# A change to a kernel

A Trainium2 kernel in Tile. Each change is traced through the code before it is run; then its result is given, and at the end why.

## The inputs

The reference program's inputs, by name, type and shape:

~~~text
L0_attn_x: float32 [8, 512, 256]
L0_attn_qkv_w: float32 [768, 256]
L0_attn_qkv_b: float32 [768]
L0_attn_w1w: float32 [64, 256]
L0_attn_w2w: float32 [64, 256]
L0_attn_r1w: float32 [64, 256]
L0_attn_r2w: float32 [64, 256]
L0_attn_memv_w: float32 [256, 256]
L0_attn_memv_b: float32 [256]
L0_attn_memg_w: float32 [16, 256]
L0_attn_memg_b: float32 [16]
L0_attn_mem_scale: float32 [16]
L0_attn_iter_mix: float32 []
L0_attn_out_w: float32 [256, 256]
L0_attn_out_b: float32 [256]
L0_attn_decay_logits: float32 [16]
L0_ffn_w1: float32 [4, 256, 1024]
L0_ffn_b1: float32 [4, 1024]
L0_ffn_w2: float32 [4, 1024, 256]
L0_ffn_b2: float32 [4, 256]
L0_ffn_wr: float32 [256, 4]
L0_ffn_br: float32 [4]
~~~

## The kernel

This version passes the check below. Parts that the changes do not touch are left out, as marked.

~~~python
from contextlib import ExitStack
import concourse.bass as bass
import concourse.tile as tile
from concourse import mybir
from concourse._compat import with_exitstack
from concourse.bass_types import dram_disjoint_views
from concourse.masks import make_identity
F32 = mybir.dt.float32
F32R = mybir.dt.float32r
BF16 = mybir.dt.bfloat16
I32 = mybir.dt.int32
AF = mybir.ActivationFunctionType
ALU = mybir.AluOpType
AX = mybir.AxisListType
PSUM = bass.MemoryType.PSUM
DRAM = bass.MemoryType.DRAM
P = 128
B, T, D, H, DH = 8, 512, 256, 16, 16
NC = T // P
KD = D // P
E, HID = 4, 1024
KH = HID // P
NL = 6
# ... lines 24 to 28 left out
NST = 4
ROW = 3 * DH
MAXROW = P - 2
VW = 32
GT = 256
ZONE = B * T + GT
# ... lines 35 to 41 stand in the diff
R_G, R_S, R_R, R_A, R_N = 0, 16, 32, 36, 37
L_W1, L_R1, L_W2, L_R2, L_G, L_U, L_N = 0, 96, 192, 288, 384, 400, 496
def f32(ap):
    return ap.bitcast(F32)
@with_exitstack
def tile_plucker_attention_moe(
    ctx: ExitStack,
    tc: tile.TileContext,
    x: bass.AP,
    wqk: bass.AP,
    wv: bass.AP,
    wm: bass.AP,
    wl: bass.AP,
    wo: bass.AP,
    qkb: bass.AP,
# ... lines 57 to 68 left out
):
    nc = tc.nc
    ET = mybir.EngineType
    keep = ctx.enter_context(tc.tile_pool(name="keep", bufs=1))
# ... lines 73 to 76 left out
    dram = ctx.enter_context(tc.tile_pool(name="dram", bufs=1, space=DRAM))
    lists = nc.dram_tensor("lists", (IDLE + GT, RW), F32, kind="Internal").ap()
    ways = dram_disjoint_views(lists, 2 * B * NC + E + 1)
    acc = nc.dram_tensor("acc", (B * T + GT, D), F32, kind="Internal").ap()
    bgd = dram.tile([E, P, 2, KH], F32, name="bgd")
# ... lines 82 to 86 left out
    with ExitStack() as sa:
        cons = sa.enter_context(tc.tile_pool(name="cons", bufs=1))
        sp_ = ExitStack()
        early = sp_.enter_context(tc.tile_pool(name="early", bufs=1, side="right"))
        px = sa.enter_context(tc.tile_pool(name="px", bufs=4))
        q1 = sa.enter_context(tc.tile_pool(name="q1", bufs=1))
        q2 = sa.enter_context(tc.tile_pool(name="q2", bufs=2))
# ... lines 94 to 101 left out
        ps_s = sa.enter_context(tc.tile_pool(name="ps_s", bufs=2, space=PSUM))
        ps_t = sa.enter_context(tc.tile_pool(name="ps_t", bufs=2, space=PSUM))
        ps_o = sa.enter_context(tc.tile_pool(name="ps_o", bufs=1, space=PSUM))
        def mm(name):
            return ps_mm.tile([P, 512], F32, tag="mm", name=name)
        xs = {}
        su = ExitStack()
        p1 = p2 = su.enter_context(tc.tile_pool(name="su", bufs=2, side="right"))
        def load_x(b):
            xs[b] = px.tile([P, NC, RW], F32, tag="x", name=f"x{b}")
            nc.sync.dma_start(
                out=xs[b][:, :, :D], in_=x[b * T : (b + 1) * T, :].rearrange("(c p) d -> p c d", p=P)
            )
        def by_rows(src):
            return src.rearrange("(k p) m -> p k m", p=P)
        def split_weight(src, n, name, eng, st=None, pool=early):
# ... lines 118 to 139 left out
        wps = mm("wps")
# ... lines 141 to 149 left out
        wo_s = split_weight(None, D, "wo", nc.vector, wof, cons)
        wr_sb = cons.tile([P, KD, E], F32, name="wr_sb")
        nc.sync.dma_start(out=wr_sb, in_=wr.rearrange("(k p) m -> p k m", p=P))
        b1g = keep.tile([P, E, 2, KH], F32, name="b1g")
        nc.sync.dma_start(out=b1g[:, :, 0, :], in_=b1.rearrange("p (e k) -> p e k", e=E))
# ... lines 155 to 160 stand in the diff
        causal = cons.tile([P, T], BF16, name="causal")
        nc.gpsimd.memset(causal, 0.0)
        nc.gpsimd.affine_select(
            out=causal[:, T - P :],
            in_=causal[:, T - P :],
            compare_op=ALU.is_ge,
            fill=-BIG,
            base=0,
            pattern=[[-1, P]],
            channel_multiplier=1,
# ... lines 171 to 179 stand in the diff
            base=0,
# ... lines 181 to 188 stand in the diff
        nc.gpsimd.memset(lower, 0.0)
        for e in range(1, E):
            nc.gpsimd.memset(lower[:, e, 0:e], 1.0)
        at_ = (tops, tops, mid, mid)
# ... lines 193 to 197 left out
        vps = [at_[2 * i].tile([P, NC, H, VW], F32, name=f"vp{i}") for i in range(2)]
# ... lines 199 to 201 left out
        mbr = early.tile([2, D], F32R, name="mbr")
        mbs = p1.tile([1, 2, D], F32R, name="mbs")
# ... lines 204 to 236 left out
        base = cons.tile([H, 2], F32, name="base")
# ... lines 238 to 244 left out
        for i in range(2):
# ... lines 246 to 259 left out
            for c in range(NC):
                at = (i * NC + c) * H
# ... lines 262 to 265 left out
        def three(ps, lhs, rhs, more=False):
# ... lines 267 to 276 left out
        p1, p2 = q1, q2
        e1 = sp_.enter_context(tc.tile_pool(name="e1", bufs=1, side="right"))
        e2 = sp_.enter_context(tc.tile_pool(name="e2", bufs=2, side="right"))
        pm = sp_.enter_context(tc.tile_pool(name="pm", bufs=4, side="right"))
        mems, scrs, xsps, vals = {}, {}, {}, {}
        def stack(b, g):
            at = (4 * b + g) % NST
# ... lines 284 to 300 left out
        def chain(fs, n=1):
            def one(i):
                fs[i]()
                if i + 1 < len(fs):
                    later(lambda: one(i + 1), n)
            later(lambda: one(0), n)
        def project(b):
            xb = xs[b][:, :, :D]
            xsp = xsps[b] = e1.tile([P, 2, KD, T], F32R, tag="xsp", name=f"xsp{b}")
            for cc in range(NC // 2):
# ... lines 311 to 317 left out
                def post(cc=cc, tp=tp):
                    cols = slice(cc * 2 * P, (cc + 1) * 2 * P)
                    tpv = tp.rearrange("p (k t) -> p k t", k=KD)
                    nc.scalar.copy(xsp[:, 0, :, cols], tpv)
                    def rest():
                        nc.vector.tensor_tensor(
                            xsp[:, 1, :, cols], tpv, f32(xsp[:, 0, :, cols]), ALU.subtract
                        )
                    return rest
                yield post
            for half in range(2):
                for m in (half, 2 + half):
# ... lines 330 to 335 left out
                    def post(m=m, ps=ps):
                        sp = e2.tile([P, 2, T], F32R, tag="qksp", name=f"qksp{b}_{m}")
                        bias = qkb_sb[:, m : m + 1]
                        nc.scalar.activation(sp[:, 0, :], ps, AF.Identity, bias=bias)
                        nc.scalar.activation(f32(sp[:, 1, :]), ps, AF.Identity, bias=bias)
                        scr = scrs[b, m] = dr.tile(
                            [8, ROW, T], F32, tag=f"scr{m}", name=f"scr{b}_{m}"
                        )
                        def rest():
                            nc.gpsimd.tensor_tensor(
                                sp[:, 1, :], f32(sp[:, 1, :]), f32(sp[:, 0, :]), ALU.subtract
                            )
                            for i, a in enumerate((0, 0, 1) if m < 2 else (0, 1, 0)):
                                nc.sync.dma_start(
                                    out=scr[:, i * DH : (i + 1) * DH, :], in_=f32(sp[:, a, :])
                                )
                        return rest
                    yield post
        def lines(b):
            xsp = xsps[b]
            pl = e1.tile([P, NC, L_N], F32, tag="pl", name=f"pl{b}")
            for c in range(NC):
# ... lines 358 to 363 left out
                def post(c=c, ps=ps):
                    nc.scalar.copy(pl[:, c, L_R1:], ps[:, : L_N - L_R1])
                    if c < NC - 1:
                        return
                    nc.gpsimd.memset(pl[0:1, 0, L_W1:L_R1], 0.0)
                    nc.sync.dma_start(
                        out=pl[1:P, :, L_W1:L_R1], in_=pl[0 : P - 1, :, L_U:]
                    )
                    nc.sync.dma_start(
                        out=pl[0:1, 1:NC, L_W1:L_R1], in_=pl[P - 1 : P, 0 : NC - 1, L_U:]
                    )
                    arg = vals[b, "arg"] = e2.tile([P, 2, NC, H], F32, tag="arg", name=f"arg{b}")
                    later(
                        lambda: nc.vector.tensor_tensor(
                            arg[:, 1], pl[:, :, L_G:L_U],
                            rowb[:, R_G : R_G + H].unsqueeze(1).to_broadcast([P, NC, H]), ALU.add,
                        ),
                        2,
                    )
                vals[b, "pl"] = pl
                yield post
        def remember(b):
            pl = vals.pop((b, "pl"))
            a1 = pl[:, :, L_W1:L_W2].rearrange("p c (g n) -> p c g n", n=6)
            a2 = pl[:, :, L_W2:L_G].rearrange("p c (g n) -> p c g n", n=6)
            G = 2 * H
            t1 = e1.tile([P, NC, G, NL], F32, tag="t1", name=f"t1_{b}")
            t2 = e1.tile([P, NC, G, NL], F32, tag="t2", name=f"t2_{b}")
# ... lines 392 to 405 left out
            pool.tensor_tensor(
                t2[:, :, :, 3:6], a1[:, :, :, 3:6], a2[:, :, :, 2:5], ALU.mult
            )
            yield
            lw = e1.tile([P, NC, H, NL], F32, tag="lw", name=f"lw{b}")
            lr = e1.tile([P, NC, H, NL], F32, tag="lr", name=f"lr{b}")
            pool.tensor_tensor(lw, t1[:, :, :H, :], t2[:, :, :H, :], ALU.subtract)
            yield
            for lo, hi in ((0, 3), (3, 0)):
                pool.tensor_tensor(
                    lr[:, :, :, lo : lo + 3],
                    t1[:, :, H:, hi : hi + 3],
                    t2[:, :, H:, hi : hi + 3],
                    ALU.subtract,
# ... lines 420 to 431 stand in the diff
                    lambda: nc.vector.tensor_reduce(rn[:, 1, :], sqs[1], AX.X, ALU.add),
                    lambda: nc.vector.tensor_scalar(rn, rn, 1e-24, None, ALU.max),
                    lambda: nc.vector.reciprocal(rn, rn),
                ]
            )
            yield
            full = [P, NC, H, NL]
            sw = e1.tile([P, NC, H], F32, tag="sw", name=f"sw{b}")
# ... lines 440 to 500 stand in the diff
            each = [P, NC, H]
            sg = e1.tile(each, F32, tag="sg", name=f"sg{b}")
            gated = e2.tile([P, NC], F32, tag="gated", name=f"gated{b}")
            nc.vector.tensor_scalar(mix, lr, al[:, 1:2], None, ALU.mult)
            chain(
                [
                    lambda: nc.vector.scalar_tensor_tensor(
                        mix.rearrange(flat), rdm.rearrange(flat), al[:, 0:1], mix.rearrange(flat),
                        ALU.mult, ALU.add,
                    ),
                    lambda: pool.tensor_tensor(mix, mix, rdm, ALU.mult),
# ... lines 512 to 544 left out
        def values(b):
            xsp = xsps.pop(b)
            vp = vps[b % 2]
            for c in range(NC):
# ... lines 549 to 556 left out
                def post(c=c, ps=ps):
                    nc.scalar.copy(
                        vp[:, c, :, 0:DH], ps[:, :D].rearrange("p (h d) -> p h d", d=DH)
                    )
                    mems[b, c] = pm.tile([P, D], F32, tag="mem", name=f"mem{b}_{c}")
                    nc.scalar.copy(mems[b, c], ps[:, D:])
                    at = xs[b][:, c, :D]
                    nc.gpsimd.tensor_tensor(at, at, cvec, ALU.add)
                yield post
        lows = {}
        def scores(b, h):
            at, p, r = (4 * b + h // 4) % NST, h % 4 // 2, h % 2
# ... lines 569 to 590 left out
        def greatest(b, g):
            at = (4 * b + g) % NST
# ... lines 593 to 601 left out
            def post():
                lt = p2.tile([32, P], F32R, tag="lt", name=f"lt{b}_{g}")
                nc.scalar.copy(lt, tp[:32, :P])
                nc.sync.dma_start(
                    out=f32(qst[at][MAXROW:]).rearrange("s i j t -> s (i j t)"), in_=f32(lt)
                )
# ... lines 608 to 612 left out
        def weigh(b, g):
            at = (4 * b + g) % NST
            pts = {}
            def bank(i, heads):
# ... lines 617 to 635 left out
                if (i, heads) in ((0, (3,)), (1, (3,)), (2, (1, 3))):
                    for _, at0 in SHARE[i]:
                        diag = pts[i][:, :, at0 : at0 + P]
                        nc.gpsimd.affine_select(
                            out=diag, in_=diag, compare_op=ALU.is_ge, fill=0.0,
                            base=0, pattern=[[0, 4], [1, P]], channel_multiplier=-1,
# ... lines 642 to 644 left out
                    outs[b, g, "ps"] = ps_o.tile([P, T], F32, tag="o", name=f"o{b}_{g}")
# ... lines 646 to 664 left out
            def turn(c):
                tp = mm(f"otp{b}_{c}")
                for g in range(4):
                    nc.tensor.transpose(
                        tp[:, g * P : (g + 1) * P], outs[b, g][:, c * P : (c + 1) * P], ident
                    )
                def after():
                    tv = tp.rearrange("p (h w) -> p h w", w=VW)
                    rr = p2.tile([P, H, 1], F32, tag="rr", name=f"rr{b}_{c}")
                    nc.vector.reciprocal(rr, tv[:, :, DH : DH + 1])
                    so[c] = p2.tile([P, D], F32, tag="so", name=f"so{b}_{c}")
                    nc.vector.tensor_tensor(
                        so[c].rearrange("p (h d) -> p h d", h=H), tv[:, :, :DH],
                        rr.to_broadcast([P, H, DH]), ALU.mult,
                    )
                return after
# ... lines 681 to 714 left out
                        sq = p1.tile([P, D], BF16, tag="sq", name=f"sqy{b}_{i}")
# ... lines 716 to 747 left out
        def route(b):
            row = xs[b]
# ... lines 750 to 789 left out
            def choose():
# ... lines 791 to 796 left out
                nc.gpsimd.iota(
                    row[:, :, R_ID : R_ID + 1].bitcast(I32), pattern=[[P, NC], [0, 1]],
                    base=b * T, channel_multiplier=1,
# ... lines 800 to 824 left out
            def gates2():
                nc.vector.reciprocal(top, top)
                got = row[:, :, R_GATE : R_GATE + E]
# ... lines 828 to 843 left out
            at = p2.tile([P, 2, NC], I32, tag="at", name=f"at{b}")
            def places():
                place = p2.tile(few, F32, tag="place", name=f"place{b}")
# ... lines 847 to 852 left out
                for k in range(2):
# ... lines 854 to 857 left out
                    nc.vector.tensor_reduce(atf[:, k, :], mine, AX.X, ALU.add)
                nc.vector.tensor_copy(at, atf)
            yield places
            for c in range(NC):
                for k in range(2):
                    nc.gpsimd.indirect_dma_start(
                        out=ways[(b * NC + c) * 2 + k],
                        out_offset=bass.IndirectOffsetOnAxis(ap=at[:, k, c : c + 1], axis=0),
                        in_=row[:, c, :],
                        in_offset=None,
                    )
                    yield
        w2r, csum = [], []
        def expert_weights(pool, raws):
# ... lines 872 to 922 stand in the diff
            lo, hi = ((0, LEAD), (LEAD, G))[i]
            n = hi - lo
# ... lines 925 to 931 stand in the diff
            until = small([P, E + 1], "until")
            past = small([P, n, E], "past")
            ge = small([P, n], "ge")
            skip = small([P, E], "skip")
            row0 = small([P, n], "row0")
            reg = small([P, 2, n], "reg", I32)
            pick = small([P, n, E], "pick")
            tables[i] = (lo, reg, pick)
# ... lines 940 to 951 stand in the diff
                )
                v.tensor_reduce(groups, full, AX.X, ALU.add)
            def cut():
                if i == 1:
                    v.tensor_tensor(groups, groups, used[:, :E], ALU.subtract)
# ... lines 957 to 993 left out
        TG = GT // P
        view = "(c p) d -> p c d"
        def idle_rows():
            idle = late["idle"]
# ... lines 998 to 1000 left out
            for e in range(E):
# ... lines 1002 to 1005 left out
                nc.sync.dma_start(
                    out=ways[2 * B * NC + e][bass.ds(end, GT), :].rearrange(view, p=P), in_=idle
                )
        late = {}
        group = {}
        ended = []
        accs = dram_disjoint_views(acc, TG)
        fins = dram_disjoint_views(out, TG)
        def reg_of(g, i, engine, most):
            lo, reg, _ = tables[int(g >= LEAD)]
            return nc.values_load(
                reg[0:1, i, g - lo : g - lo + 1], engines=[engine], min_val=0, max_val=most
            )
        def fetch_rows(g):
            xg = late["xg"][g % 6]
# ... lines 1021 to 1043 stand in the diff
            xg = group[g]["xg"]
            prev = late["f2"].tile([P, TG, D], F32, tag="prev", name=f"prev{g}")
            for c in range(TG):
                nc.gpsimd.indirect_dma_start(
                    out=prev[:, c, :], out_offset=None,
                    in_=acc[: LEAD_B * T, :] if g < LEAD else acc[:, :], in_offset=ids(g, c),
                )
            lo, _, pick = tables[int(g >= LEAD)]
            mine = late["f2"].tile([P, TG, E], F32, tag="fmine", name=f"fmine{g}")
            nc.vector.tensor_tensor(
                mine, xg[:, :, R_GATE : R_GATE + E],
                pick[:, g - lo : g - lo + 1, :].to_broadcast([P, TG, E]), ALU.mult,
            )
            gate = late["f2"].tile([P, TG], F32, tag="gate", name=f"gate{g}")
            nc.vector.tensor_reduce(gate, mine, AX.X, ALU.add)
            group[g].update(prev=prev, gate=gate)
        def turn(g):
            xg = group[g]["xg"]
            tp = mm(f"xt{g}").rearrange("p (k t) -> p k t", k=KD)
            for k in range(KD):
                for i in range(TG):
                    nc.tensor.transpose(
                        tp[:, k, i * P : (i + 1) * P], xg[:, i, k * P : (k + 1) * P], ident
                    )
            xsp = late["f2"].tile([P, 2, KD, GT], F32R, tag="xgs", name=f"xgs{g}")
            nc.scalar.copy(xsp[:, 0], tp)
            nc.vector.tensor_tensor(xsp[:, 1], tp, f32(xsp[:, 0]), ALU.subtract)
# ... lines 1071 to 1083 stand in the diff
            gr["hf"][m] = hf = late["f3"].tile([P, GT], F32, tag="hf", name=f"hf{g}_{m}")
            nc.scalar.activation(hf, ps, AF.Gelu, bias=gr["bg"][:, 0, m : m + 1])
        def lead(g, m):
            gr = group[g]
            bg, hf = gr["bg"], gr["hf"].pop(m)
            gr["hs"][m] = hs = late["f6"].tile([P, 2, GT], F32R, tag="hs", name=f"hs{g}_{m}")
            nc.scalar.activation(hs[:, 0, :], hf, AF.Identity, bias=bg[:, 1, m : m + 1])
            nc.vector.scalar_tensor_tensor(
                hs[:, 1, :], hf, bg[:, 1, m : m + 1], f32(hs[:, 0, :]), ALU.add, ALU.subtract
            )
        def outputs(g, m):
# ... lines 1095 to 1104 stand in the diff
                    nc.tensor.matmul(
                        gr["ps"][:, c * D : (c + 1) * D], lhsT=hs[:, a, c * P : (c + 1) * P],
                        rhs=w2r[0][:, bass.ds(gr["e"], 1), w, m, :].rearrange("p e d -> p (e d)"),
                        start=(c == 0 and m == 0 and n == 0),
                        stop=(c == TG - 1 and m == KH - 1 and n == 2),
                    )
        def add(g):
            gr = group[g]
            gr["z"] = z = late["f2"].tile([P, TG, D], F32, tag="z", name=f"z{g}")
            for c in range(TG):
                nc.vector.scalar_tensor_tensor(
                    z[:, c, :], gr["ps"][:, c * D : (c + 1) * D], gr["gate"][:, c : c + 1],
                    gr["prev"][:, c, :], ALU.mult, ALU.add,
                )
                nc.gpsimd.indirect_dma_start(
                    out=accs[c], out_offset=ids(g, c), in_=z[:, c, :], in_offset=None
                )
        def finish(g):
            gr = group[g]
# ... lines 1124 to 1146 left out
            for c in range(TG):
# ... lines 1148 to 1150 left out
                for p in first:
                    tc.add_manual_dep(
                        store.ins, p.ins.name,
                        mybir.DependencyInfo(
                            mybir.DependencyClass.Sync, mybir.DependencyReason.DATA
                        ),
                        reason="a row's results in their order",
                    )
# ... lines 1159 to 1170 stand in the diff
                if before_ is not None:
                    lead(*before_)
                before_ = (g, m) if g < G else None
# ... lines 1174 to 1227 stand in the diff
        }
        def step(kind, b):
            if not 0 <= b < B:
                return
            if (kind, b) not in work:
                work[kind, b] = made[kind](b)
            f = next(work[kind, b], None)
            if f is not None:
                later(f)
        def aux(names, b, h):
            settle()
            for k in names:
# ... lines 1240 to 1243 left out
                elif k in "OR":
                    step(k, b - (2 if k == "R" and h < 8 else 1))
                elif k == "r":
                    step("R", b - 2)
                elif k == "W":
                    if "W" in work:
                        f = next(work["W"], None)
                        if f is not None:
                            later(f)
                elif k in "gG":
                    q = 4 * b + h // 4 - 1
                    if 0 <= q < 4 * B:
                        if k == "g":
                            work["G", q] = greatest(q // 4, q % 4)
                        f = next(work["G", q])
# ... lines 1259 to 1306 stand in the diff
                    if i == 0:
                        turns[w] = weigh(w // 4, w % 4)
                    for bank in BANKS[(0, 3, 6, 8)[i] : (3, 6, 8, 10)[i]]:
                        banks.append((turns[w][0], bank))
                    if i == 3:
                        sums.append((turns[w][1], 0))
# ... lines 1313 to 1318 stand in the diff
                        banks[j][0](*banks[j][1])
                    next(tri, None)
# ... lines 1321 to 1327 stand in the diff
            for s in range(SWITCH, END):
                slot(s)
            settle()
            heavy.close()
            late["f1"] = sa.enter_context(tc.tile_pool(name="f1", bufs=1, reuse_waits="tile"))
            for k, n in (("f2", 2), ("f3", 3), ("f6", 6)):
                late[k] = sa.enter_context(tc.tile_pool(name=k, bufs=n, reuse_waits="tile"))
# ... lines 1335 to 1341 stand in the diff
                base=B * T, channel_multiplier=1,
            )
            nc.sync.dma_start(out=acc[B * T :, :].rearrange(view, p=P), in_=late["idle"][:, :, :D])
# ... lines 1345 to 1354 stand in the diff
                assert not pending
                yield from idle_rows()
                for f in table(1):
                    f()
                    yield
                late["done"] = True
# ... lines 1361 to 1368 stand in the diff
    comps = [0, 1, 2, 3, 1, 2]
    def lines(w):
        return w.reshape(H, 4, D)[:, comps, :].reshape(H * 6, D)
    qkv_w, qkv_b = a["attn_qkv_w"], a["attn_qkv_b"]
    arrays = {
        "x": a["attn_x"].reshape(B * T, D),
# ... lines 1375 to 1402 left out
def kernel(**inputs):
# ... lines 1404 to 1407 left out
    for name, v in arrays_of(inputs).items():
        feeds[f"in_{name}"] = v
        dt = mybir.dt.from_np(v.dtype)
        args.append(nc.dram_tensor(f"in_{name}", v.shape, dt, kind="ExternalInput").ap())
    args.append(nc.dram_tensor("out_y", (B * T + GT, D), F32, kind="ExternalOutput").ap())
# ... lines 1413 to 1416 left out
~~~

## The check

Each version is built for the chip and then run in the instruction-level simulator with its race detector on. The run must end, and the outputs must be finite and agree with the reference within bounds. A version can fail by a data race, a semaphore race, a deadlock, NaN or inf, wrong values, a read of memory that it has not written, or a refusal by the build. The simulator fills memory that was never written with NaN and refuses most reads of bytes that still belong to an earlier tile. Tile gives a tile its slot at its first write; tiles of one tag take their slots in the order in which the code first writes them, while other ready work may be reordered; a deadlock over slots is found when the kernel is built.

## Change 1, to the kernel above

~~~diff
--- before.py
+++ after.py
@@ -35,7 +35,7 @@
 G = 2 * B * T // GT + E - 1
 IDLE = E * ZONE
 NG = B * T // GT
-LEAD, LEAD_B = 10, 6
+LEAD, LEAD_B = 14, 5
 assert LEAD <= (2 * LEAD_B * T - E * (GT - 1)) // GT
 RW = 264
 R_GATE, R_ID = D, D + E
@@ -155,6 +155,15 @@
         gel = keep.tile([P, E, KH], F32, name="gel")
         nc.scalar.activation(gel, b1g[:, :, 0, :], AF.Gelu)
         nc.vector.tensor_scalar(b1g[:, :, 1, :], gel, -1.0, None, ALU.mult)
+        gelr = keep.tile([P, 2, E, KH], F32R, name="gelr")
+        nc.vector.tensor_copy(gelr[:, 0], gel)
+        nc.vector.tensor_tensor(gelr[:, 1], gel, f32(gelr[:, 0]), ALU.subtract)
+        numi = cons.tile([P, G], I32, name="numi")
+        nc.gpsimd.iota(numi, pattern=[[1, G]], base=0, channel_multiplier=0)
+        nums = cons.tile([P, G], F32, name="nums")
+        nc.gpsimd.tensor_copy(nums, numi)
+        steps = cons.tile([P, NG], F32, name="steps")
+        nc.gpsimd.tensor_scalar(steps, nums[:, :NG], float(GT), None, ALU.mult)
         nc.sync.dma_start(out=bgd.rearrange("e p s k -> p e s k"), in_=b1g)
         vb_sb = cons.tile([P, KD], F32, name="vb_sb")
         nc.sync.dma_start(out=vb_sb, in_=vb)
@@ -171,9 +180,9 @@
         )
         ones = cons.tile([P, P], F32, name="ones")
         nc.gpsimd.memset(ones, 1.0)
-        before = cons.tile([P, P], F32, name="before")
+        tri = p1.tile([P, P], F32, tag="tri", name="tri")
         nc.gpsimd.affine_select(
-            out=before,
+            out=tri,
             in_=ones,
             compare_op=ALU.is_gt,
             fill=0.0,
@@ -181,8 +190,12 @@
             pattern=[[1, P]],
             channel_multiplier=-1,
         )
+        before = early.tile([P, P], F32R, name="before")
+        nc.gpsimd.tensor_copy(before, tri)
+        onesr = early.tile([P, P], F32R, name="onesr")
+        nc.gpsimd.tensor_copy(onesr, ones)
         before_b = cons.tile([P, P], BF16, name="before_b")
-        nc.gpsimd.tensor_copy(before_b, before)
+        nc.gpsimd.tensor_copy(before_b, tri)
         ones_b = cons.tile([P, P], BF16, name="ones_b")
         nc.gpsimd.memset(ones_b, 1.0)
         lower = cons.tile([P, E, E], F32, name="lower")
@@ -420,12 +433,13 @@
                 )
             yield
             rn = e1.tile([P, 2, NC * H], F32, tag="rn", name=f"rn{b}")
-            NO = H * NL * NL
+            both = [P, 2, NC, H, NL]
+            rdm_mix = e1.tile(both, F32, tag="t2", name=f"rdm_mix{b}")
+            rdm, mix = rdm_mix[:, 0], rdm_mix[:, 1]
             sqs = []
             for i, ln in enumerate((lw, lr)):
-                sq = e2.tile([P, NO], F32, tag="ou", name=f"sq{b}_{i}")[:, : NC * H * NL]
-                sqs.append(sq.rearrange("p (c n) -> p c n", n=NL))
-                nc.scalar.square(sq.rearrange("p (c h n) -> p c h n", c=NC, h=H), ln)
+                nc.scalar.square(rdm_mix[:, i], ln)
+                sqs.append(rdm_mix[:, i].rearrange("p c h n -> p (c h) n"))
             chain(
                 [
                     lambda: nc.vector.tensor_reduce(rn[:, 0, :], sqs[0], AX.X, ALU.add),
@@ -440,61 +454,73 @@
             pool.tensor_tensor(
                 sw, rn[:, 0, :].rearrange("p (c h) -> p c h", h=H), dec[:, 1], ALU.mult
             )
-            both = [P, 2, NC, H, NL]
             lws_lrd = e1.tile(both, F32, tag="t1", name=f"lws_lrd{b}")
             lws, lrd = lws_lrd[:, 0], lws_lrd[:, 1]
-            rdm_mix = e1.tile(both, F32, tag="t2", name=f"rdm_mix{b}")
-            rdm, mix = rdm_mix[:, 0], rdm_mix[:, 1]
             pool.tensor_tensor(lws, lw, sw.unsqueeze(3).to_broadcast(full), ALU.mult)
+            HF, NO = H // 2, H // 2 * NL * NL
+            mat = [P, HF, NL, NL]
             ous = {}
-            def outer(c):
-                ous[c] = ou = e2.tile([P, NO], F32, tag="ou", name=f"ou{b}_{c}")
-                mat = [P, H, NL, NL]
+            cuts = e1.tile([P, 3, 2, NO], F32R, tag="pl", name=f"cuts{b}")
+            cuts = [cuts[:, i] for i in range(3)]
+            cuts.append(e1.tile([P, 2, NO], F32R, tag="cut", name=f"cut{b}"))
+            got, n_cut = {}, [0]
+            def split(key, x, eng):
+                got[key] = at = cuts[n_cut[0] % 4]
+                n_cut[0] += 1
+                chain(
+                    [
+                        lambda: nc.scalar.copy(at[:, 0, :], x),
+                        lambda: eng.tensor_tensor(at[:, 1, :], x, f32(at[:, 0, :]), ALU.subtract),
+                    ]
+                )
+            def ahead(i):
+                if i >= 2 * NC:
+                    return
+                hf, c = divmod(i, NC)
+                if c > 1:
+                    if c == 2:
+                        ous["run"] = e1.tile([P, NO], F32, tag="run", name=f"run{b}_{hf}")
+                    run = ous["run"]
+                    pool.tensor_tensor(run, run if c > 2 else ous[i - 2, 0], ous[i - 1, 0], ALU.add)
+                    split((i, 1), run, nc.vector)
+                hs = slice(hf * HF, (hf + 1) * HF)
+                ous[i, 0] = ou = e2.tile([P, NO], F32, tag="ou", name=f"ou{b}_{i}")
                 pool.tensor_tensor(
-                    ou.rearrange("p (h i j) -> p h i j", h=H, i=NL),
-                    lws[:, c].unsqueeze(3).to_broadcast(mat),
-                    lw[:, c].unsqueeze(2).to_broadcast(mat),
+                    ou.rearrange("p (h i j) -> p h i j", h=HF, i=NL),
+                    lws[:, c, hs].unsqueeze(3).to_broadcast(mat),
+                    lw[:, c, hs].unsqueeze(2).to_broadcast(mat),
                     ALU.mult,
                 )
-            yield
-            outer(0)
+                split((i, 0), ou, pool)
+            yield
+            ahead(0)
             pool.tensor_tensor(lrd, lr, dec[:, 0].unsqueeze(3).to_broadcast(full), ALU.mult)
             yield
-            run = None
-            for c in range(NC):
-                ou = ous.pop(c)
-                for hf in range(2):
-                    cols = slice(hf * (NO // 2), (hf + 1) * (NO // 2))
-                    ps = mm(f"cum{b}_{c}_{hf}")
-                    nc.tensor.matmul(
-                        ps[:, : NO // 2], lhsT=before, rhs=ou[:, cols],
-                        start=True, stop=(run is None),
-                    )
-                    if run is not None:
+            ahead(1)
+            yield
+            for i in range(2 * NC):
+                hf, c = divmod(i, NC)
+                ps = mm(f"cum{b}_{hf}")[:, :NO]
+                parts = [(before, got[i, 0])]
+                if c > 0:
+                    parts.append((onesr, got[(i, 1) if c > 1 else (i - 1, 0)]))
+                n = 2 * len(parts)
+                for lhsT, x in parts:
+                    for k in range(2):
+                        n -= 1
                         nc.tensor.matmul(
-                            ps[:, : NO // 2], lhsT=ones, rhs=run[:, cols], start=False, stop=True
+                            ps, lhsT=lhsT, rhs=x[:, k],
+                            start=(lhsT is before and k == 0), stop=(n == 0),
                         )
-                    if (c, hf) in ((0, 0), (1, 1), (2, 0)):
-                        outer(c + 1)
-                    if (c, hf) == (0, 1):
-                        run = ou
-                    if (c, hf) == (1, 0):
-                        new = e1.tile([P, NO], F32, tag="run", name=f"run{b}")
-                        pool.tensor_tensor(new, run, ou, ALU.add)
-                    if (c, hf) == (1, 1):
-                        run = new
-                    if (c, hf) == (2, 1):
-                        pool.tensor_tensor(run, run, ou, ALU.add)
-                    def post(c=c, hf=hf, ps=ps):
-                        pv = ps[:, : NO // 2].rearrange("p (h i j) -> p h i j", h=H // 2, i=NL)
-                        hs = slice(hf * (H // 2), (hf + 1) * (H // 2))
-                        nc.vector.tensor_tensor(
-                            pv, pv,
-                            lrd[:, c, hs, :].unsqueeze(2).to_broadcast([P, H // 2, NL, NL]),
-                            ALU.mult,
-                        )
-                        nc.vector.tensor_reduce(rdm[:, c, hs, :], pv, AX.X, ALU.add)
-                    yield post
+                def post(i=i, c=c, hf=hf, ps=ps):
+                    ahead(i + 2)
+                    hs = slice(hf * HF, (hf + 1) * HF)
+                    pv = ps.rearrange("p (h i j) -> p h i j", h=HF, i=NL)
+                    nc.vector.tensor_tensor(
+                        pv, pv, lrd[:, c, hs, :].unsqueeze(2).to_broadcast(mat), ALU.mult
+                    )
+                    nc.vector.tensor_reduce(rdm[:, c, hs, :], pv, AX.X, ALU.add)
+                yield post
             flat = "p c h n -> p (c h n)"
             arg = vals.pop((b, "arg"))
             score = arg[:, 0].rearrange("p c h -> p (c h)")
@@ -872,51 +898,53 @@
             w2r.append(pool.tile([P, E, 2, KH, D], F32R, name="w2r"))
             csum.append(pool.tile([P, D], F32, name="csum"))
             w, cs = w2r[0], csum[0]
-            bb = keep.tile([E, D], F32, name="b2b") if 0 else raws.tile([E, D], F32, tag="b2b", bufs=1, name="b2b")
-            parts = raws.tile([P, 2, D], F32, tag="cparts", bufs=1, name="cparts")
-            n = 1
-            pieces = [(e, q) for e in range(E) for q in range(KH // n)]
+            late["spare"] = px.tile([P, NC, RW], F32, tag="x", name="spare")
+            bb = raws.tile([E, D], F32, name="b2b")
+            pieces = [(e, q) for e in range(E) for q in range(KH)]
             got = {}
             def load(i):
                 e, q = pieces[i]
-                got[i] = raws.tile([P, n, D], F32, tag="raw", name=f"w2raw{e}_{q}")
+                got[i] = late["spare"][:, i % 4, :D]
                 nc.sync.dma_start(
                     out=got[i],
-                    in_=w2[e].rearrange("(m p) d -> p m d", p=P)[:, q * n : (q + 1) * n, :],
-                )
-            load(0)
-            load(1)
+                    in_=w2[e].rearrange("(m p) d -> p m d", p=P)[:, q, :],
+                )
+            for i in range(4):
+                load(i)
             nc.sync.dma_start(out=bb, in_=b2)
             yield
             for i, (e, q) in enumerate(pieces):
                 raw = got.pop(i)
-                ms = slice(q * n, (q + 1) * n)
-                nc.scalar.copy(w[:, e, 0, ms, :], raw)
-                for k in range(n):
-                    by, part = gel[:, e, q * n + k : q * n + k + 1], parts[:, i % 2, :]
-                    if i < 2:
-                        nc.vector.tensor_scalar(part, raw[:, k, :], by, None, ALU.mult)
-                    else:
-                        nc.vector.scalar_tensor_tensor(
-                            part, raw[:, k, :], by, part, ALU.mult, ALU.add
-                        )
-                nc.vector.tensor_tensor(
-                    w[:, e, 1, ms, :], raw, f32(w[:, e, 0, ms, :]), ALU.subtract
-                )
-                if i + 2 < len(pieces):
-                    load(i + 2)
+                nc.scalar.copy(w[:, e, 0, q, :], raw)
+                nc.gpsimd.tensor_tensor(
+                    w[:, e, 1, q, :], raw, f32(w[:, e, 0, q, :]), ALU.subtract
+                )
+                if i + 4 < len(pieces):
+                    load(i + 4)
                 if i % 2:
                     yield
             ps = mm("csum")
-            for i in range(2):
-                nc.tensor.matmul(
-                    ps[:, :D], lhsT=ones, rhs=parts[:, i, :], start=(i == 0), stop=False
-                )
+            n = 3 * len(pieces)
+            for i, (e, q) in enumerate(pieces):
+                for a, k in ((0, 0), (0, 1), (1, 0)):
+                    n -= 1
+                    nc.tensor.matmul(
+                        ps[:1, :D], lhsT=gelr[:, a, e, q : q + 1], rhs=w[:, e, k, q, :],
+                        start=(i + a + k == 0), stop=(n == 0),
+                    )
+                if i % 4 == 3 and n:
+                    yield
+            row = raws.tile([1, D], F32, name="csrow")
+            def post():
+                nc.vector.tensor_copy(row, ps[:1, :D])
+            yield post
+            yield
+            ps = mm("csums")
+            nc.tensor.matmul(ps[:, :D], lhsT=ones[:1, :], rhs=row, start=True, stop=False)
             nc.tensor.matmul(ps[:, :D], lhsT=ones[:E, :], rhs=bb, start=False, stop=True)
-            def post():
+            def post2(ps=ps):
                 nc.vector.tensor_copy(cs, ps[:, :D])
-            yield post
-        steps = cons.tile([P, NG], F32, name="steps")
+            yield post2
         used = cons.tile([P, E + 1], F32, name="used")
         tables = {}
         def table(i):
@@ -925,7 +953,7 @@
             pool = late["f1"] if i else cons
             def small(shape, name, dt=F32):
                 return pool.tile(shape, dt, name=f"{name}{i}")
-            num = small([P, n], "num")
+            num = nums[:, :n]
             count = small([P, E], "count")
             full = small([P, E, NG], "full")
             groups = small([P, E], "groups")
@@ -940,12 +968,10 @@
             wide, long = [P, E, NG], [P, n, E]
             v = nc.vector
             def whole():
-                nc.gpsimd.iota(reg[:, 0, :], pattern=[[1, n]], base=0, channel_multiplier=0)
                 v.tensor_tensor(count, ends, starts, ALU.subtract)
                 if i == 0:
                     v.tensor_scalar(count, count, float(1 - GT), None, ALU.add)
             def fill():
-                v.tensor_copy(num, reg[:, 0, :])
                 v.tensor_tensor(
                     full, count.unsqueeze(2).to_broadcast(wide),
                     steps.unsqueeze(1).to_broadcast(wide), ALU.is_gt,
@@ -1021,23 +1047,30 @@
             at = reg_of(g, 0, ET.SP, IDLE)
             nc.sync.dma_start(out=xg, in_=lists[bass.ds(at, GT), :].rearrange(view, p=P))
             group[g] = dict(xg=xg, hs={}, hf={})
-        def fetch_weights(g):
+        PARTS = [(k, half) for half in range(2) for k in range(KD)]
+        def fetch_weights(g, i):
             gr = group[g]
-            gr["w1g"], gr["raw"], gr["bg"] = late["w1g"][g % 2], late["raw"], late["bg"][g % 4]
-            e = reg_of(g, 1, ET.SP, E - 1)
+            if i == 0:
+                gr["bg"] = late["bg"][g % 4]
+                gr["e"] = reg_of(g, 1, ET.SP, E - 1)
+                nc.sync.dma_start(
+                    out=gr["bg"], in_=bgd[bass.ds(gr["e"], 1)].rearrange("e p s k -> p (e s) k")
+                )
+            k, half = PARTS[i]
             nc.sync.dma_start(
-                out=gr["raw"], in_=w1[bass.ds(e, 1)].rearrange("e (k p) h -> p (e k) h", p=P)
-            )
-            nc.sync.dma_start(
-                out=gr["bg"], in_=bgd[bass.ds(e, 1)].rearrange("e p s k -> p (e s) k")
+                out=late["raw"][i],
+                in_=w1[bass.ds(gr["e"], 1)].rearrange("e (k p) h -> p (e k) h", p=P)[
+                    :, k, half * (HID // 2) : (half + 1) * (HID // 2)
+                ],
             )
         def ids(g, c):
             return bass.IndirectOffsetOnAxis(
                 ap=group[g]["xg"][:, c, R_ID : R_ID + 1].bitcast(I32), axis=0
             )
-        def split(g, k, half):
+        def split(g, i):
+            k, half = PARTS[i]
             cols = slice(half * (HID // 2), (half + 1) * (HID // 2))
-            w1g, raw = group[g]["w1g"], group[g]["raw"][:, k, cols]
+            w1g, raw = late["w1g"][g % 2], late["raw"][i]
             nc.scalar.copy(w1g[:, 0, k, cols], raw)
             nc.vector.tensor_tensor(w1g[:, 1, k, cols], raw, f32(w1g[:, 0, k, cols]), ALU.subtract)
         def gather(g):
@@ -1071,13 +1104,12 @@
             group[g]["xsp"] = xsp
         def hidden(g, m):
             gr = group[g]
-            pool, tag = ((ps_s, "s"), (ps_t, "t"))[m % 2]
-            ps = pool.tile([P, T], F32, tag=tag, name=f"h{g}_{m}")[:, :GT]
+            ps = late["h"][(g * KH + m) % 3][:, :GT]
             n = 0
             for k in range(KD):
                 for w, a in ((0, 0), (0, 1), (1, 0)):
                     nc.tensor.matmul(
-                        ps, lhsT=gr["w1g"][:, w, k, m * P : (m + 1) * P],
+                        ps, lhsT=late["w1g"][g % 2][:, w, k, m * P : (m + 1) * P],
                         rhs=gr["xsp"][:, a, k, :], start=(n == 0), stop=(n == 3 * KD - 1),
                     )
                     n += 1
@@ -1095,10 +1127,7 @@
             gr = group[g]
             if m == 0:
                 gr["e"] = reg_of(g, 1, ET.PE, E - 1)
-                if g % 2:
-                    gr["ps"] = mm(f"y{g}")
-                else:
-                    gr["ps"] = ps_o.tile([P, T], F32, tag="o", name=f"y{g}")
+                gr["ps"] = late["y"][g % 2]
             hs = gr["hs"].pop(m)
             for c in range(TG):
                 for n, (a, w) in enumerate(((0, 0), (0, 1), (1, 0))):
@@ -1159,12 +1188,12 @@
                 ended.append(store)
             group.pop(g)
             yield
+        SPLITS = (3, 4, 7, 1)
         LAGY = 4
-        HALVES = [(k, half) for half in range(2) for k in range(KD)]
         def experts():
-            fin = iter(())
+            fins_ = []
             before_ = None
-            for s in range(G * KH + LAGY + 8):
+            for s in range(G * KH + 20):
                 g, m = divmod(s, KH)
                 if g < G:
                     hidden(g, m)
@@ -1174,54 +1203,101 @@
                 n = s - LAGY
                 if 0 <= n < G * KH:
                     outputs(*divmod(n, KH))
-                if g + 1 < G:
-                    if m == 1:
-                        fetch_weights(g + 1)
-                    if m == 2 and g + 2 < G:
-                        fetch_rows(g + 2)
-                    if m >= 5:
-                        split(g + 1, *HALVES[m - 5])
-                    if m == 5:
-                        turn(g + 1)
-                if m == 0 and 0 < g < G:
-                    split(g, *HALVES[3])
-                g -= 1
-                if 0 <= g:
-                    if m == LAGY:
-                        add(g)
-                        fin = finish(g)
-                    if m == LAGY + 1:
-                        next(fin)
-                        if g + 1 < G:
-                            gather(g + 1)
-                    if m > LAGY + 1:
-                        next(fin)
+                if m == 0 and g + 2 < G:
+                    fetch_rows(g + 2)
+                if m in SPLITS:
+                    i = SPLITS.index(m)
+                    to = g + 1 if m > 2 else g
+                    if 0 < to < G:
+                        split(to, i)
+                        if to + 1 < G:
+                            fetch_weights(to + 1, i)
+                if m == 5 and g + 1 < G:
+                    turn(g + 1)
+                if m == LAGY and 0 <= g - 1 < G:
+                    add(g - 1)
+                    fins_.append(finish(g - 1))
+                if m == LAGY + 1 and 0 <= g - 1 < G:
+                    next(fins_[0])
+                    if g < G:
+                        gather(g)
+                if m in (0, 2) and fins_:
+                    next(fins_[0])
+                    if m == 2:
+                        fins_.pop(0)
                 yield
         LAG = 6
         SWITCH = 16 * (B - 1) + 14
         END = 16 * B + LAG + 2
+        FIRST = """
+            X m m
+            X m m
+            X m m
+            X m m
+            g,m X G,L
+            m L L
+            L X -
+            - M M
+            g,M M,m m,G
+            M M M
+            V V -
+            M M M
+            g,V M M,G
+            V M M
+            - M M
+            M - M
+        """
         PLAN = """
-            gX m G,R
-            X m m
-            L,R m r
-            m L,r X
-            g,m L,r X,G
-            L X,r -
-            X m,r M
-            m,r M V,W
-            g,O,M O G,V,W,M
-            O O,M O,r,W
-            O,M V,W O
-            O,M O O,W
-            g,M O,r G,O,W
-            M V,W M
-            M R M,W
-            M,W - R,W
+            gX X G,R
+            m,X L L
+            m,R L L
+            X r -
+            gX,m r,M,m M,G
+            X,r M M
+            M r M
+            r M V
+            g,O O V,G
+            O O,M O,M,r
+            O r,M O,V
+            O,M O O,M
+            g,O,r M O,G
+            M V M
+            - R,M -
+            M - R,M
         """
-        PLAN = [
-            [[k for k in place if k not in ",-"] for place in line.split()]
-            for line in PLAN.strip().splitlines()
-        ]
+        LAST = """
+            g - G,R
+            m - -
+            m,R - r
+            - r -
+            g r,m m,G
+            W r W
+            W r W
+            W r W
+            g,O,W O G,O,W
+            O,W r W
+            O,W O,W O
+            O,W O O,W
+            g,O,W O,W G,O,W
+            W W r
+            W R W
+            W - R
+            g,W W,R G,W
+            W W W
+            W R W
+            W r W
+            r W r
+            W r W
+            r - r
+            - r -
+        """
+        FIRST, PLAN, LAST = (
+            [
+                [[k for k in place if k not in ",-"] for place in line.split()]
+                for line in plan.strip().splitlines()
+            ]
+            for plan in (FIRST, PLAN, LAST)
+        )
         work = {}
         made = {
             "X": project, "L": lines, "V": values, "M": remember, "O": post, "R": route
@@ -1259,48 +1335,49 @@
                         if f is not None:
                             later(f)
         with tc.manual_schedule(engines={ET.PE, ET.Activation, ET.DVE, ET.Pool}):
-            for k in "X X - L X L X L L S X X V V M M V M M V M M M - - - - M M M M M M".split():
+            for k in "X X - L X L X L L S X X V V M M V M M V M M M - - - - M M M".split():
                 if k == "S":
                     stack(0, 0)
                     stack(0, 1)
                 aux(k.strip("-S"), -1, 0)
-            stepi = cons.tile([P, NG], I32, name="stepi")
-            nc.gpsimd.iota(stepi, pattern=[[GT, NG]], base=0, channel_multiplier=0)
-            nc.vector.tensor_copy(steps, stepi)
             turns = {}
             def slot(s):
                 b, h = divmod(s, 16)
                 q = s + LAG
-                if h == 0 and b + 1 < B:
-                    load_x(b + 1)
+                if s == 0:
+                    load_x(1)
+                if h == 13 and b + 2 < B:
+                    load_x(b + 2)
                 if q % 4 == 0 and 8 <= q < 16 * B:
                     stack(q // 16, q % 16 // 4)
-                if s == 16 * (B - 1) + 7:
+                if s == 16 * (B - 1) + 5:
                     sp_.close()
                     last = sa.enter_context(
                         tc.tile_pool(name="last", bufs=1, side="right", reuse_waits="tile")
                     )
                     raws = sa.enter_context(
-                        tc.tile_pool(name="raws", bufs=2, side="right", reuse_waits="tile")
+                        tc.tile_pool(name="raws", bufs=1, side="right", reuse_waits="tile")
                     )
                     work["W"] = expert_weights(last, raws)
-                if s == 16 * (B - 1) + 8:
-                    chain(table(0))
+                if s == 16 * (LEAD_B + 1) + 4:
+                    chain(table(0), 4)
                 if s == SWITCH:
                     top.close()
                     fw = sa.enter_context(
                         tc.tile_pool(name="fw", bufs=1, side="right", reuse_waits="tile")
                     )
                     late["w1g"] = [fw.tile([P, 2, KD, HID], F32R, name="w1g0")]
-                    late["raw"] = fw.tile([P, KD, HID], F32, name="raw")
+                    late["raw"] = [fw.tile([P, HID // 2], F32, name=f"raw{i}") for i in range(4)]
                     two = px.tile([P, NC, RW], F32, tag="x", name="xg01")
                     late["xg"] = [two[:, i * TG : (i + 1) * TG, :] for i in range(2)]
                     late["bg"] = [fw.tile([P, 2, KH], F32, name=f"bg{i}") for i in range(4)]
                     fetch_rows(0)
-                    fetch_weights(0)
+                    for i in range(4):
+                        fetch_weights(0, i)
                     fetch_rows(1)
-                if 0 <= s - SWITCH - 6 < 4:
-                    split(0, *HALVES[s - SWITCH - 6])
+                if 0 <= s - SWITCH - 3 < 4:
+                    split(0, s - SWITCH - 3)
+                    fetch_weights(1, s - SWITCH - 3)
                 banks, sums = [], []
                 w, i = divmod(s - LAG, 4)
                 if 0 <= w < 4 * B:
@@ -1313,6 +1390,7 @@
                 if i < 2 and 0 <= w - 1 < 4 * B:
                     sums.append((turns[w - 1][1], 1 + i))
                 tri = scores(b, h) if b < B else iter(())
+                plan = (PLAN if b else FIRST)[h] if b < B - 1 else LAST[s - 16 * (B - 1)]
                 for j in range(3):
                     settle()
                     if j < len(banks):
@@ -1321,7 +1399,7 @@
                     if j == 1:
                         for f, a in sums:
                             f(a)
-                    aux(PLAN[h][j] + ["W"] * (b == B), b, h)
+                    aux(plan[j], b, h)
             for s in range(SWITCH):
                 slot(s)
         with tc.manual_schedule():
@@ -1335,7 +1413,7 @@
             f1 = late["f1"]
             late["w1g"].append(f1.tile([P, 2, KD, HID], F32R, name="w1g1"))
             late["xg"] += [f1.tile([P, TG, RW], F32, name=f"xg{i}") for i in range(2, 6)]
-            late["idle"] = px.tile([P, NC, RW], F32, tag="x", name="idle")[:, :TG, :]
+            late["idle"] = late["spare"][:, :TG, :]
             nc.gpsimd.memset(late["idle"], 0.0)
             nc.gpsimd.iota(
                 late["idle"][:, :, R_ID : R_ID + 1].bitcast(I32), pattern=[[P, TG], [0, 1]],
@@ -1345,10 +1423,18 @@
             nc.sync.dma_start(
                 out=ways[-1][IDLE : IDLE + GT, :].rearrange(view, p=P), in_=late["idle"]
             )
+            late["h"] = [
+                pool.tile([P, T], F32, tag=tag, name=f"h{i}")
+                for i, (pool, tag) in enumerate(((ps_s, "s"), (ps_s, "s"), (ps_t, "t")))
+            ]
+            late["y"] = [
+                pool.tile([P, T], F32, tag=tag, name=f"y{i}")
+                for i, (pool, tag) in enumerate(((ps_t, "t"), (ps_o, "o")))
+            ]
             turn(0)
             gather(0)
             def rest():
-                for k in "rOrOOOOOOOOOOO..............RRR......R.RRRRRRRR":
+                for k in "rOrOOOOOOOOOOO..............R..R..R.......R..R..R..R..R..R..R..R..R.":
                     aux(k.replace(".", ""), B, 15)
                     yield
                 settle()
@@ -1361,8 +1447,7 @@
             left = rest()
             for s, _ in enumerate(experts()):
                 assert "done" in late or s < (LEAD - 2) * KH
-                for _ in range(2):
-                    next(left, None)
+                next(left, None)
 def arrays_of(inputs):
     import numpy as np
     a = {k.split("_", 1)[1]: np.asarray(v) for k, v in inputs.items()}
~~~

### Trace

1. Hunks in order.
- `LEAD, LEAD_B = 14, 5`: lead group count and the batches behind them.
- `gelr` (keep, F32R), `numi`, `nums`, `steps`: new constants.
- `tri` (su), `before`, `onesr` (early, F32R).
- `remember`: squares go into `rdm_mix` (tag t2); `cuts` in tags pl and cut; half-width `ou`; `run`; matmuls in split F32R.
- `expert_weights`: `late["spare"]` (tag x), column sums on the tensor engine, `row`, two `mm` banks.
- `table`: `num = nums[:, :n]`.
- `fetch_weights`/`split` in four parts; `hidden`, `outputs` on fixed `late["h"]`, `late["y"]`.
- `experts` order, `fins_`, the three plans, `load_x` timing, pool close at s=117, `table(0)` at s=100, spare as idle, rest string.

2. Constants. (2·5·512 − 4·255)//256 = 4100//256 = 16, and 14 ≤ 16, so the assert holds. G = 32+3 = 35. `nums` holds 0..34, and both n=14 and n=21 are prefixes, the same local numbers the removed iota gave. `steps` = 0,256,…,3840, as `stepi` gave. All values are exact in fp32.

3. Is `before` written before use, and of a legal type? affine_select fills `tri`, then Pool copies it to `before` and `before_b`. `onesr` copies `ones`. lhsT and rhs of the cum matmuls are both F32R. Values 0 and 1 survive rounding.

4. Tag t2. `t2` is [P,4,32,6] and `rdm_mix` [P,2,4,16,6]: 768 elements each. Its first write, `nc.scalar.square(rdm_mix[:, i], ln)`, is issued after the last `t2` read, the lr subtract. The reductions read the squares before the posts write `rdm`. Each order is a tile dependency.

5. Tag pl: pl is 4·496·4 = 7936 B; cuts 3·2·288·4 = 6912 B. It fits. Which cut does each i take? (0,0)→0; (1,0)→1; (2,1)→2, (2,0)→3; (3,1)→0, (3,0)→1; (4,0)→2; (5,0)→3; (6,1)→0, (6,0)→1; (7,1)→2, (7,0)→3. `ahead(3)` sits in post(1), after matmul 1 has read 0 and 1. `ahead(4)` sits in post(2), after matmul 2 has read 2 and 3. `ahead(7)` sits in post(5), after matmul 5 has read 3 and 2. No cut is overwritten before its reader is issued.

6. Is a cut issued before its matmul? In a slot each place has two settles. M steps at places p, p+1, p+2 carry i=0,1,2. post(0) runs at the first settle of p+1, the copy at the second, the subtract at the first of p+2; matmul 2 follows the second of p+2. In time. The in-place `run` update of `ahead(3)` runs in post(1), at the first settle of p+2 too, but registered after the subtract of (2,1). It comes second if pending work keeps registration order; `later` and `settle` are left out.

7. The prologue has one settle per place, which would be too tight for step 6. It holds 10 M; FIRST has 12 m, total 22; PLAN's next batches take 18 M plus 4 m. Visible yields besides the left-out lines are 7 up to `ahead(1)`. With three in the left-out lines, the tenth M ends at `ahead(1)` and the cums begin in FIRST. The 18th is then the last cum, before L(b+1) rewrites pl. The counts fit, though three yields rest on left-out lines.

8. `ou` has two slots; ou i takes the slot of ou i−2, whose last reader at c≥2, a `run` add, is issued before it. At c=0 the last reader is again an earlier `run` add, at c=1 the earlier split's subtract, and each is issued before it.

9. X counts: FIRST 6, PLAN 6, against 2+4 yields. L and V are 4 each. O: 12 in PLAN, 12 in the rest string. Route: 2+10 = 12 for a middle batch, 12 for batch 7. Batch 6 gets 13; `next(..., None)` absorbs a spare one.

10. Tag x, four slots. x(b+2) loads at h=13 of b into the slot of x(b−2); its last route step is row 12. `spare` takes x4's slot at s=117 (route(4) ended in batch 6). `xg01` takes x5's at s=126; route(5) ends at row 13, s=125. No circular wait.

11. `table(0)` at s=100. Route(4) has had 2+2+1 = 5 steps, and 12−8 = 4 come before the scatters, so its counts are issued. Route(5) starts at s=110. The functions that read `ends` run first. Registers are needed at s=126.

12. Pool close at s=117: the last m is row 4, j=2. A deferred tail of that step would run after `sp_.close()`; the old plan also had its last m (row 7) after its close at s=119. The tail lines are left out.

13. W: yields 1+16+7+1+1+1 = 27; LAST gives 35. `post` reads `ps` late, but `yield post` and the bare `yield` leave a settle before `ps` is rebound. The sum starts once (i+a+k==0), stops at the 96th matmul, and stays in its own bank. Partition 0 is broadcast by `ones[:1, :]` with the row in partition 0. The omitted low×low term is tiny. `load(i+4)` follows both readers of the same spare column.

14. Weights. Split m=3,4,7 of g and m=1 of g+1 give parts 0..3. `hidden(g,0..3)` needs parts 0,1 and `hidden(g,4)` needs 2,3; part 3 lands at m=1. Group 0 is split at s=129..132, under END=136, and group 1's raws are fetched there. `group[g+2]` exists at m=0 before m=3. `gr["e"]` of SP is last used at m=1 of g−1, before PE's value replaces it at s=8g+4.

15. PSUM: h on s,s,t; y on t,o: exactly five slots. Each is its own bank, so a start on one leaves another's written bits alone. y[g%2] is added at 8g+12 and rewritten at 8g+20. These stay held throughout the experts; the visible rest work uses `mm`, while route's PSUM use is left out.

16. `fins_`: nexts at m=5, 0, 2, three as before. The last are s=285, 288, 290, under 300.

17. Rest: the string is 68 long; idle rows and table(1) must fit in 28 more before fetch_rows(14) at s=96. Four experts and a table of roughly ten functions would fit.

18. Space: `ou` −2304, `run` −1152, `cut` +2304, constants about +1.5 KB against removed raw buffers and `num`. Growth is small.

19. Weighing: no certain fault appears on the printed lines. The riskiest new access is the in-place `run` update against the deferred subtract; the chain's earlier registration closes it. The fixed s/t/o banks and the pool close lean on left-out lines. The forecast is a pass.

Verdict before the run: it passes the check (chance of passing: 70 in 100).

### Result

The version passed the check.

## Why change 1 passed

A near version produced NaN or inf:

~~~text
NonfiniteError: lists has 13992 nan elements, 20.703125%
~~~

From that version to this one:

~~~diff
--- before.py
+++ after.py
@@ -917,5 +917,5 @@
                 raw = got.pop(i)
                 nc.scalar.copy(w[:, e, 0, q, :], raw)
-                nc.vector.tensor_tensor(
+                nc.gpsimd.tensor_tensor(
                     w[:, e, 1, q, :], raw, f32(w[:, e, 0, q, :]), ALU.subtract
                 )
@@ -1253,5 +1253,5 @@
             m,R L L
             X r -
-            gX,m M,m M,G
+            gX,m r,M,m M,G
             X,r M M
             M r M
@@ -1259,5 +1259,5 @@
             g,O O V,G
             O O,M O,M,r
-            O M O,V
+            O r,M O,V
             O,M O O,M
             g,O,r M O,G
@@ -1271,5 +1271,5 @@
             m,R - r
             - r -
-            g m m,G
+            g r,m m,G
             W r W
             W r W
~~~

The fragile place is the number of route steps per batch. A row reaches `lists` only when `step("R", b)` advances `route` to its `indirect_dma_start`, and the last two yields are c=3, k=0 and 1. The new `PLAN` gives 2 steps at rows 14 and 15 and 10 in the later batch: 12. Batches 0 to 5 get 12, batch 6 gets 13, and batch 7 gets 12. The old rest string also gave batch 7 12 and passed, so 12 suffice.

The near version lacks `r` in `gX,m r,M,m M,G` and `O r,M O,V`, so batches 0 to 4 get 10. It also lacks it in `g r,m m,G`, so batch 5 gets 11. Nothing steps those generators later, and their last scatters are never issued.

The message fits: 13992 / 0.20703125 = 67584 = 256·264, one `fetch_rows` read, and 13992 = 53·264. So 53 whole rows were unwritten, likely the share of a missing c=3 chunk in the first group. The message names no group.

The `nc.vector` to `nc.gpsimd` swap changes the engine, not which bytes are written. The deciding rule, that only an advanced generator issues its scatter, comes from the code.

On a chip. No chip run of this version is shown, and a pass in the simulator leaves that open.

The trace in hindsight. Step 9 decided it, counting 12 route steps per middle batch, 13 for batch 6 and 12 for batch 7; step 10 placed the last one before the slot's reload. Recounted, these hold. The trace never checked 12 against a known need: step 11's "12 − 8 = 4" assumed the total, though the old rest string's 12 steps for batch 7 would have bounded it. Step 19 ranked the in-place `run` update as riskiest instead of the scatter count. Steps 6, 7, 12, 15 and 17 rested on left-out lines (`later`, three yields, the deferred tail, route's PSUM use, table's length). The pass shows no failure from those doubts in the simulator.

To carry over. When a change rewrites a hand-written schedule that advances generators, count the steps each batch gets before its rows are read and compare them with a count known to finish the generator, since `next(..., None)` hides a spare step and `step` itself does not report a missing one.
